# A change to a kernel

A Trainium2 kernel in Tile for eight cores. Each change is traced through the code before it is run; then its result is given, and at the end why.

## The inputs

From the reference program:

~~~python
kernel_name = 'mk_seq_postln_d1_jaxref_r4_cfb98f'
_drawn_inputs = setup_float32
def setup_float32(seed: int=0):
    np.random.seed(seed)
    _w = jnp.asarray
    def _L0_attn_setup():
        import jax, jax.numpy as jnp
        import numpy as np
        B, T, C = (8, 512, 256)
        key = jax.random.key(0)
        ks = jax.random.split(key, 5)
        s_in = 1.0 / np.sqrt(C)
        s3 = 1.0 / np.sqrt(3 * C)
        return {'x': jax.random.normal(ks[0], (B, T, C), dtype=jnp.float32), 'w_attn': jax.random.normal(ks[1], (C, 3 * C), dtype=jnp.float32) * s_in, 'b_attn': jnp.zeros((3 * C,), dtype=jnp.float32), 'w_proj': jax.random.normal(ks[2], (C, C), dtype=jnp.float32) * s_in, 'b_proj': jnp.zeros((C,), dtype=jnp.float32)}
    _L0_attn_in = _L0_attn_setup()
    def _L0_ffn_setup():
        import jax, jax.numpy as jnp
        import numpy as np
        CAPACITY_RATIO = 0.75
        key = jax.random.key(0)
        k1, k2, k3 = jax.random.split(key, 3)
        B, L, D = (4, 2048, 256)
        x = jax.random.normal(k1, (B, L, D), dtype=jnp.float32)
        w_router = jax.random.normal(k2, (D,), dtype=jnp.float32) * 0.02
        w_block = jax.random.normal(k3, (D, D), dtype=jnp.float32) * 0.02
        return {'x': x, 'w_router': w_router, 'w_block': w_block}
    _L0_ffn_in = _L0_ffn_setup()
    _d = {'L0_attn_x': _L0_attn_in['x'], 'L0_attn_w_attn': _L0_attn_in['w_attn'], 'L0_attn_b_attn': _L0_attn_in['b_attn'], 'L0_attn_w_proj': _L0_attn_in['w_proj'], 'L0_attn_b_proj': _L0_attn_in['b_proj'], 'L0_ffn_w_router': _L0_ffn_in['w_router'], 'L0_ffn_w_block': _L0_ffn_in['w_block']}
    _x0 = _d['L0_attn_x']
    _d['L0_attn_x'] = jax.random.normal(jax.random.fold_in(jax.random.key(0), 1), (2, 4096, 256), dtype=_x0.dtype)
    del _x0
    return _d
def setup_float32(seed=0):
    import zlib
    import numpy as np
    out = dict(_drawn_inputs(seed))
    spreads = {'L0_attn_b_attn': (0.0, 0.1), 'L0_attn_b_proj': (0.0, 0.1)}
    factors = {}
    for name, (base, spread) in spreads.items():
        noise = np.random.default_rng([zlib.crc32(name.encode()), seed]).standard_normal(out[name].shape)
        drawn = base * np.exp(spread * noise) if base else spread * noise
        out[name] = jnp.asarray(drawn.astype(out[name].dtype))
    for name, factor in factors.items():
        out[name] = (out[name] * factor).astype(out[name].dtype)
    return out
def setup_inputs():
    return {k: jnp.asarray(v).astype(jnp.bfloat16) for k, v in setup_float32(0).items()}
~~~

## The kernel

This version passes the check below.

~~~python
from concourse import mybir, bass
import concourse.tile as tile
from concourse.libnrt import PhysicalAddress, logical_to_physical_core_id
from concourse.kernels.custom_comms.operand import get_peer_info
F32 = mybir.dt.float32
BF = mybir.dt.bfloat16
I32 = mybir.dt.int32
A = mybir.AluOpType
AF = mybir.ActivationFunctionType
ET = mybir.EngineType
AX = mybir.AxisListType
GROUPS = [list(range(8))]
KSEL = 3072
NOUT = 4096 - KSEL
NT = (2, 4, 4)
EPS = 1e-5
VW = 260
GC = 0.044715
GK = 0.7978845608028654
SAFE = 55.0
def input_shard_spec():
    return {}
def _phys(arm, r):
    p = logical_to_physical_core_id(arm.logical - arm.logical % 8 + r, arm.node_id_4, trn_type="TRN2")
    return PhysicalAddress.from_phys(p, node_id=arm.node_id_4) if isinstance(p, int) else p
def kernel(tc, ins, outs):
    nc = tc.nc
    x = ins["L0_attn_x"]
    out = outs[0]
    w_attn, b_attn = ins["L0_attn_w_attn"], ins["L0_attn_b_attn"]
    w_proj, b_proj = ins["L0_attn_w_proj"], ins["L0_attn_b_proj"]
    w_r, w_b = ins["L0_ffn_w_router"], ins["L0_ffn_w_block"]
    V, S, G, T = nc.vector, nc.scalar, nc.gpsimd, nc.tensor
    with tc.sbuf_pool(name="const", bufs=1) as cp, \
            tc.sbuf_pool(name="pp", bufs=4) as pp, tc.sbuf_pool(name="cmp", bufs=12) as cmp_, tc.sbuf_pool(name="cmq", bufs=6) as cmq, \
            tc.sbuf_pool(name="wk", bufs=2) as wk, tc.sbuf_pool(name="w1", bufs=1) as w1, \
            tc.psum_pool(name="psS", bufs=3) as psS, \
            tc.psum_pool(name="psC", bufs=1) as psC, \
            tc.psum_pool(name="psA", bufs=2) as psA, \
            tc.psum_pool(name="psM", bufs=1) as psM, \
            tc.manual_schedule():
        pid = nc.sync.partition_id()
        wqk_in = cp.tile([128, 2, 512], BF, name="wqk_in")
        wv_in = cp.tile([128, 2, 256], BF, name="wv_in")
        wp = cp.tile([128, 2, 256], BF, name="wp")
        wblk = cp.tile([128, 2, 256], BF, name="wblk")
        bq = cp.tile([128, 2], BF, name="bq")
        bv = cp.tile([128, 2], BF, name="bv")
        bp = cp.tile([1, 256], BF, name="bp")
        wr = cp.tile([1, 256], BF, name="wr")
        xc = [cp.tile([128, 4, 256], BF, name=f"xc{b}") for b in range(2)]
        xo = [cp.tile([128, 4, 256], BF, name=f"xo{b}") for b in range(2)]
        wa3 = w_attn.rearrange("(h p) n -> p h n", p=128)
        xc_view = [x[b].rearrange("(g r p) c -> r p g c", g=4, r=8, p=128) for b in range(2)]
        xo_view = [x[b].rearrange("(g p r) c -> r p g c", g=4, p=128, r=8) for b in range(2)]
        def ld(t, view):
            nc.sync.dma_start(out=t[:], in_=view[bass.ds(pid, 1)].rearrange("r p g c -> p (r g) c"))
        S.dma_start(out=wqk_in[:], in_=wa3[:, :, 0:512])
        ld(xc[0], xc_view[0])
        ld(xo[0], xo_view[0])
        S.dma_start(out=wv_in[:], in_=wa3[:, :, 512:768])
        nc.sync.dma_start(out=wp[:], in_=w_proj.rearrange("(h p) n -> p h n", p=128))
        ld(xc[1], xc_view[1])
        S.dma_start(out=bq[:], in_=b_attn[0:256].rearrange("(h p) -> p h", p=128))
        S.dma_start(out=bv[:], in_=b_attn[512:768].rearrange("(h p) -> p h", p=128))
        ld(xo[1], xo_view[1])
        S.dma_start(out=bp[:], in_=b_proj.rearrange("(o n) -> o n", o=1))
        nc.sync.dma_start(out=wr[:], in_=w_r.rearrange("(o n) -> o n", o=1))
        nc.sync.dma_start(out=wblk[:], in_=w_b.rearrange("(h p) n -> p h n", p=128))
        onesb = cp.tile([128, 128], BF, name="onesb")
        V.memset(onesb[:], 1.0)
        ident = cp.tile([128, 128], BF, name="ident")
        G.affine_select(ident[:], onesb[:], [[-1, 128]], A.is_equal, 0.0, base=0, channel_multiplier=1)
        ones32 = cp.tile([128, 128], F32, name="ones32")
        V.memset(ones32[:], 1.0)
        halfb = cp.tile([128, 1], BF, name="halfb")
        V.memset(halfb[:], 0.5)
        pidv = V.partition_id()
        rtab = cp.tile([128, 8], F32, name="rtab")
        G.iota(rtab[:], [[1, 8]], base=0, channel_multiplier=0, allow_small_or_imprecise_dtypes=True)
        rcol = cp.tile([128, 1], F32, name="rcol")
        V.tensor_copy(rcol[:], rtab[:, bass.ds(pidv, 1)])
        ident32 = cp.tile([128, 128], F32, name="ident32")
        G.affine_select(ident32[:], ones32[:], [[-1, 128]], A.is_equal, 0.0, base=0, channel_multiplier=1)
        mhalf = cp.tile([128, 2], F32, name="mhalf")
        V.memset(mhalf[:], -0.5)
        PB = [cp.tile([128, 4, 128], BF, name=f"PB{i}") for i in range(2)]
        mio = w1.tile([128, 4, 64], F32, name="big2")
        G.iota(mio[:], [[-128, 4], [8, 64]], base=0, channel_multiplier=-1, allow_small_or_imprecise_dtypes=True)
        riota = cp.tile([128, 128], F32, name="riota")
        G.iota(riota[:], [[1, 128]], base=0, channel_multiplier=-8, allow_small_or_imprecise_dtypes=True)
        kio = {}
        for n in (2, 4):
            kio[n] = cp.tile([128, n], F32, name=f"kio{n}")
            G.iota(kio[n][:], [[1, n]], base=1, channel_multiplier=n, allow_small_or_imprecise_dtypes=True)
        phalf = cp.tile([128, 1], F32, name="phalf")
        G.memset(phalf[:], 0.5)
        lim = {}
        for n in (2, 4):
            lim[n] = cp.tile([128, n], F32, name=f"lim{n}")
            G.memset(lim[n][:, 0:n // 2], NOUT + 0.75)
            G.memset(lim[n][:, n // 2:n], 2.0 * (NOUT + 0.75) - 4096.0)
        gtab = cp.tile([128, 4], F32, name="gtab")
        G.iota(gtab[:], [[1024, 4]], base=0, channel_multiplier=0, allow_small_or_imprecise_dtypes=True)
        for t in PB:
            G.memset(t[:], 0.0)
        XT = [cp.tile([128, 4, 8, 256], BF, name=f"XT{b}") for b in range(2)]
        VX = [cp.tile([128, 4, 8, VW], BF, name=f"VX{b}") for b in range(2)]
        nmall = [cp.tile([128, 8, 1], F32, name=f"nmall{b}") for b in range(2)]
        vo = [cp.tile([128, 4, VW], BF, name=f"vo{b}") for b in range(2)]
        xcT = [cp.tile([128, 4, 2, 128], BF, name=f"xcT{b}") for b in range(2)]
        xoT = [cp.tile([128, 2, 512], BF, name=f"xoT{b}") for b in range(2)]
        GT = [cp.tile([128, 2, 512], BF, name=f"GT{b}") for b in range(2)]
        xn2 = cp.tile([128, 2, 4], F32, name="xn2")
        nm = cp.tile([128, 2], F32, name="nm")
        def xT(b, g, j, h):
            return XT[b][:, g, j, h * 128:(h + 1) * 128]
        slots = {"m": psM, "u": psM, "s": psS, "av": psA}
        def pt_(tag, shape, dt):
            return slots[tag].tile(shape, dt, name=tag)
        def evac(eng, o, i):
            V.tensor_copy(o, i) if eng == "v" else S.copy(o, i)
        def transp_c(b, gp, tag, eng):
            ps = pt_(tag, [128, 2, 2, 128], BF)
            for k in range(2):
                for h in range(2):
                    T.transpose(ps[:, k, h, :], xc[b][:, 2 * gp + k, h * 128:(h + 1) * 128], ident[:])
            evac(eng, xcT[b][:, 2 * gp:2 * gp + 2], ps[:])
        def transp_o(b, h, tag, eng):
            ps = pt_(tag, [128, 512], BF)
            for g in range(4):
                T.transpose(ps[:, g * 128:(g + 1) * 128], xo[b][:, g, h * 128:(h + 1) * 128], ident[:])
            evac(eng, xoT[b][:, h, :], ps[:])
        def make_G(b, ch, tag, eng):
            ps = pt_(tag, [128, 512], F32)
            for h in range(2):
                T.matmul(ps[:], wqk[:, h, ch * 128:(ch + 1) * 128], xoT[b][:, h, :], start=h == 0, stop=h == 1)
            if eng == "v":
                V.tensor_scalar(GT[b][:, ch, :], ps[:], gb[:, ch:ch + 1], None, A.add)
            else:
                S.activation(GT[b][:, ch, :], ps[:], AF.Identity, bias=gb[:, ch:ch + 1])
        def make_V(b, g, tag, eng):
            ps = pt_(tag, [128, 256], F32)
            for h in range(2):
                T.matmul(ps[:], xcT[b][:, g, h, :], wvp[:, h, :], start=h == 0, stop=False)
            T.matmul(ps[:], onesb[0:1, :], bias1[:], start=False, stop=True)
            evac(eng, vo[b][:, g, 0:256], ps[:])
        def norms(b, engs):
            for g in range(4):
                if engs[g] == "v":
                    junk = wk.tile([128, 256], BF, name="junk")
                    V.scalar_tensor_tensor(junk[:], xc[b][:, g, :], 1.0, xc[b][:, g, :], A.mult, A.mult, accum_out=xn2[:, b, g:g + 1])
                else:
                    junk = wk.tile([128, 256], F32, name="sq")
                    S.activation(junk[:], xc[b][:, g, :], AF.Square, accum_out=xn2[:, b, g:g + 1])
            V.tensor_reduce(nm[:, b:b + 1], xn2[:, b, :], axis=AX.X, op=A.max)
        def bcast(cc, k, dst, src, local=None):
            inc = cc.remote_dma_broadcast_einops(dst, src, remote_sem=cc.sems[k], local_sem=local, repeat="R p f -> S p R f")
            return (k, inc, dst)
        def send_xT(cc, k, b, g, local=None):
            return bcast(cc, k, XT[b][:, g], xcT[b][:, g, :, :].rearrange("p h n -> p (h n)"), local)
        def send_V(cc, k, b, g, local=None):
            return bcast(cc, k, VX[b][:, g], vo[b][:, g, :], local)
        def transpose_w(src, col0, tag, eng, name):
            t = pp.tile([128, 2, 256], BF, name="P")
            ps = pt_(tag, [128, 2, 256], BF)
            for dh in range(2):
                for ch in range(2):
                    T.transpose(ps[:, dh, ch * 128:(ch + 1) * 128], src[:, ch, col0 + dh * 128: col0 + dh * 128 + 128], ident[:])
            evac(eng, t[:], ps[:])
            return t
        def wprod(o, lT, r_, ch, tag, eng):
            ps = pt_(tag, [128, 256], F32)
            for dh in range(2):
                T.matmul(ps[:], lT[:, dh, ch * 128:(ch + 1) * 128], r_[:, dh, :], start=dh == 0, stop=dh == 1)
            evac(eng, o[:, ch, :], ps[:])
        ALL = [XT[0][:], VX[0][:], nmall[0][:], nmall[1][:]]
        mask = cp.tile([128, 4, 64], BF, name="mask")
        with tc.collective(replica_groups=GROUPS, shared_outs=ALL, sems=10) as cc:
            warm = psM.tile([128, 512], F32, name="m")
            for _ in range(26):
                T.matmul(warm[:, 0:128], onesb[:], onesb[:], start=True, stop=True)
            V.memset(vo[0][:, :, 256:VW], 1.0)
            V.memset(vo[1][:, :, 256:VW], 1.0)
            V.tensor_scalar(mask[:], mio[:], rcol[:, 0:1], 0.0, A.add, A.is_lt)
            V.tensor_scalar(mask[:], mask[:], -30000.0, None, A.mult)
            norms(0, "vvss")
            wqT = transpose_w(wqk_in, 0, "m", "v", "wqT")
            wkT = transpose_w(wqk_in, 256, "u", "s", "wkT")
            transp_c(0, 0, "av", "v")
            transp_c(0, 1, "av", "s")
            incs = [bcast(cc, 8, nmall[0][:], nm[:, 0:1])]
            incs.append(send_xT(cc, 0, 0, 0))
            incs.append(send_xT(cc, 1, 0, 1))
            wqk = cp.tile([128, 2, 256], BF, name="wqk")
            wprod(wqk, wqT, wkT, 0, "m", "v")
            wprod(wqk, wqT, wkT, 1, "u", "s")
            wvT = transpose_w(wv_in, 0, "s", "v", "wvT")
            gb = cp.tile([128, 2], F32, name="gb")
            ps = psS.tile([128, 2], F32, name="s")
            for ch in range(2):
                for dh in range(2):
                    T.matmul(ps[:, ch:ch + 1], wkT[:, dh, ch * 128:(ch + 1) * 128], bq[:, dh:dh + 1], start=dh == 0, stop=dh == 1)
            V.tensor_copy(gb[:], ps[:])
            transp_o(0, 0, "av", "v")
            transp_o(0, 1, "av", "s")
            ps = psM.tile([1, 256], F32, name="u")
            for dh in range(2):
                T.matmul(ps[:], bv[:, dh:dh + 1], wp[:, dh, :], start=dh == 0, stop=dh == 1)
            bias1 = cp.tile([1, 256], BF, name="bias1")
            V.tensor_tensor(bias1[:], ps[:], bp[:], A.add)
            wvp = cp.tile([128, 2, 256], BF, name="wvp")
            wprod(wvp, wvT, wp, 0, "m", "v")
            wprod(wvp, wvT, wp, 1, "u", "s")
            make_G(0, 0, "s", "v")
            make_G(0, 1, "s", "s")
            make_V(0, 0, "av", "v")
            make_V(0, 1, "av", "s")
            incs.append(send_V(cc, 4, 0, 0))
            incs.append(send_V(cc, 5, 0, 1))
            cat = [cp.tile([128, 2], F32, name=f"cat{b}") for b in range(2)]
            flags = [cp.tile([1, 1], I32, name=f"flag{b}") for b in range(2)]
            def g_norm(b):
                gsq = w1.tile([128, 2, 512], BF, name="big2")
                V.tensor_tensor(gsq[:], GT[b][:], GT[b][:], A.mult)
                yield
                ps = psM.tile([128, 4], F32, name="m")
                for g in range(4):
                    for h in range(2):
                        T.matmul(ps[:, g:g + 1], gsq[:, h, g * 128:(g + 1) * 128], onesb[:, 0:1], start=h == 0, stop=h == 1)
                V.tensor_reduce(cat[b][:, 0:1], ps[:], axis=AX.X, op=A.max)
                yield
            def x_norm(b):
                V.tensor_reduce(cat[b][:, 1:2], nmall[b][:, :, 0], axis=AX.X, op=A.max)
                yield
                ps = psM.tile([1, 2, 128], F32, name="m")
                for k in range(2):
                    T.matmul(ps[:, k, :], cat[b][:, k:k + 1], ident32[:], start=True, stop=True)
                xm = wk.tile([1, 2], F32, name="xm")
                V.tensor_reduce(xm[:], ps[:], axis=AX.X, op=A.max)
                V.tensor_scalar(flags[b][:], xm[:, 0:1], xm[:, 1:2], (SAFE * 16.0) ** 2, A.mult, A.is_gt)
                yield
            cc.wait_inc(cc.sems[8], incs[0][1], acquire=[nmall[0][:]])
            for _ in g_norm(0):
                pass
            for _ in x_norm(0):
                pass
            make_V(0, 2, "av", "s")
            make_V(0, 3, "av", "s")
            incs.append(send_xT(cc, 2, 0, 2))
            incs.append(send_V(cc, 6, 0, 2))
            incs.append(send_xT(cc, 3, 0, 3))
            incs.append(send_V(cc, 7, 0, 3))
            norms(1, "vvss")
            incs.append(bcast(cc, 9, nmall[1][:], nm[:, 1:2]))
            for k, inc, dst in incs[1:]:
                cc.wait_inc(cc.sems[k], inc, acquire=[dst])
        wrB = cp.tile([128, 256], F32, name="wrB")
        lo = cp.tile([128, 1], F32, name="lo")
        stp = cp.tile([128, len(NT)], F32, name="stp")
        def rows():
            wsum = cp.tile([1, 1], F32, name="wsum")
            wrc = cp.tile([1, 256], F32, name="wrc")
            V.tensor_reduce(wsum[:], wr[:], axis=AX.X, op=A.add)
            V.tensor_scalar(wsum[:], wsum[:], 1.0 / 256.0, None, A.mult)
            V.tensor_scalar(wrc[:], wr[:], wsum[:, 0:1], None, A.subtract)
            yield
            ps = psM.tile([128, 256], F32, name="m")
            T.matmul(ps[:], ones32[0:1, :], wrc[:], start=True, stop=True)
            S.copy(wrB[:], ps[:])
            yield
            junk = wk.tile([128, 256], BF, name="junk")
            wn = cp.tile([128, 1], F32, name="wn")
            V.scalar_tensor_tensor(junk[:], wrB[:], 1.0, wrB[:], A.mult, A.mult, accum_out=wn[:])
            G.tensor_tensor(wn[:], wn[:], phalf[:], A.pow)
            G.tensor_scalar(lo[:], wn[:], -16.05, None, A.mult)
            f = 2.0 * 16.05
            for k, n in enumerate(NT):
                f /= 128.0 * n
                G.tensor_scalar(stp[:, k:k + 1], wn[:], f, None, A.mult)
            yield
        def slow(b):
            ri3 = w1.tile([128, 8, 128], F32, name="big1")
            for R in range(8):
                V.tensor_scalar(ri3[:, R, :], riota[:], 128.0 * R, None, A.add)
            with tc.For_i(0, 4) as g:
                mo = wk.tile([128, 1], F32, name="mo")
                acc = w1.tile([128, 257], F32, name="acc")
                V.memset(mo[:], -1e30)
                V.memset(acc[:], 0.0)
                with tc.For_i(0, 4) as gp:
                    thr = wk.tile([128, 1], F32, name="thr")
                    V.tensor_tensor(thr[:], gtab[:, bass.ds(g, 1)], gtab[:, bass.ds(gp, 1)], A.subtract)
                    V.tensor_tensor(thr[:], thr[:], rcol[:], A.add)
                    am = w1.tile([128, 8, 128], F32, name="big2")
                    V.tensor_scalar(am[:], ri3[:], thr[:, 0:1], -1e30, A.is_gt, A.mult)
                    for hf in range(2):
                        ps = psS.tile([128, 4, 128], F32, name="s")
                        for h in range(2):
                            T.matmul(ps[:], GT[b][:, h, bass.ds(g * 128, 128)],
                                     XT[b][:, bass.ds(gp, 1), 4 * hf:4 * hf + 4, h * 128:(h + 1) * 128].rearrange("p o r n -> p (o r) n"),
                                     start=h == 0, stop=h == 1)
                        V.tensor_tensor(am[:, 4 * hf:4 * hf + 4, :], ps[:], am[:, 4 * hf:4 * hf + 4, :], A.add)
                    mn = wk.tile([128, 1], F32, name="mn")
                    V.tensor_reduce(mn[:], am[:], axis=AX.XY, op=A.max)
                    V.tensor_tensor(mn[:], mn[:], mo[:], A.max)
                    nmx = wk.tile([128, 1], F32, name="nmx")
                    V.tensor_scalar(nmx[:], mn[:], -1.0 / 16.0, None, A.mult)
                    al = wk.tile([128, 1], F32, name="al")
                    S.activation(al[:], mo[:], AF.Exp, bias=nmx[:, 0:1], scale=1.0 / 16.0)
                    V.tensor_copy(mo[:], mn[:])
                    Pr = w1.tile([128, 8, 128], BF, name="Pr")
                    S.activation(Pr[:], am[:], AF.Exp, bias=nmx[:, 0:1], scale=1.0 / 16.0)
                    pt = psM.tile([128, 8, 128], BF, name="m")
                    for R in range(8):
                        T.transpose(pt[:, R, :], Pr[:, R, :], ident[:])
                    Pk = w1.tile([128, 8, 128], BF, name="Pk")
                    V.tensor_copy(Pk[:], pt[:])
                    av = psA.tile([128, 512], F32, name="av")
                    for R in range(8):
                        T.matmul(av[:, 0:257], Pk[:, R, :], VX[b][:, bass.ds(gp, 1), R, 0:257].rearrange("p o n -> p (o n)"),
                                 start=R == 0, stop=R == 7, skip_group_check=True)
                    V.scalar_tensor_tensor(acc[:], acc[:], al[:, 0:1], av[:, 0:257], A.mult, A.add)
                rs_ = wk.tile([128, 1], F32, name="rDs")
                V.reciprocal(rs_[:], acc[:, 256:257])
                xbg = xo[b][:, bass.ds(g, 1), :].rearrange("p o n -> p (o n)")
                V.scalar_tensor_tensor(xbg, acc[:, 0:256], rs_[:, 0:1], xbg, A.mult, A.add)
            V.memset(GT[b][:], 0.0)
            V.memset(VX[b][:].rearrange("p g r n -> p (g r) n")[:, :, 0:256], 0.0)
        def guard(b):
            fv = nc.values_load(flags[b][0:1, 0:1], min_val=0, max_val=1)
            with tc.If(fv > 0):
                slow(b)
        def prep1():
            def alt():
                return "m" if ulock[0] else "u"
            yield from rows()
            transp_c(1, 0, "m", "v")
            transp_c(1, 1, alt(), "s")
            yield
            transp_o(1, 0, "m", "v")
            transp_o(1, 1, alt(), "s")
            yield
            make_V(1, 0, "m", "v")
            make_V(1, 1, alt(), "s")
            yield
            make_V(1, 2, "m", "v")
            make_V(1, 3, alt(), "s")
            yield
            make_G(1, 0, "m", "v")
            make_G(1, 1, alt(), "s")
            yield
            with tc.collective(replica_groups=GROUPS, shared_outs=[XT[1][:], VX[1][:]], sems=10) as cc:
                loc = cc.sems[9]
                inc = []
                for g in range(4):
                    inc += [send_xT(cc, g, 1, g, loc), send_V(cc, 4 + g, 1, g, loc)]
                for k, n_, dst in inc:
                    cc.wait_inc(cc.sems[k], n_, acquire=[dst])
            sent1.append((cc, loc, len(inc)))
            yield from g_norm(1)
            yield from x_norm(1)
        sent1 = []
        ulock = [False]
        rb = [[cp.tile([128, 8, 256], BF, name=f"rb{b}{g}") for g in range(4)] for b in range(2)]
        hh = [[cp.tile([128, 256], F32, name=f"hh{b}{g}") for g in range(4)] for b in range(2)]
        yu = [[cp.tile([128, 256], F32, name=f"yu{b}{g}") for g in range(4)] for b in range(2)]
        dz = hh
        row = [cp.tile([128, 512], F32, name=f"row{b}") for b in range(2)]
        SETS = [(0, 2), (2, 3), (3, 4)]
        sc0 = cp.tile([128, 4], F32, name="sc0")
        sc1 = [cp.tile([128, z - a], F32, name=f"sc1{k}") for k, (a, z) in enumerate(SETS)]
        sx = [cp.tile([128, 8, z - a], F32, name=f"sx{k}") for k, (a, z) in enumerate(SETS)]
        sel = [cp.tile([128, 4], F32, name=f"sel{b}") for b in range(2)]
        ffn_done = [0, 0]
        npb = [0]
        pcn = psC.tile([128, 4], F32, name="c")
        ncount = [0]
        r2s = [cp.tile([128, 4], F32, name=f"r2s{b}") for b in range(2)]
        rowd = [0, 0]
        def emit_S(grp):
            b, g, kind, gp, j0 = grp
            ps = psS.tile([128, 4, 128], F32, name="s")
            q0 = g * 128
            if kind == "B":
                P = PB[npb[0] % 2]
                npb[0] += 1
                for j in range(4):
                    for h in range(2):
                        T.matmul(ps[:, j, 0:64], xT(b, gp, j0 + j, h), GT[b][:, h, q0 + 64:q0 + 128], start=h == 0 and j == 0, stop=False, skip_group_check=True)
                T.matmul(ps[:, :, 0:64], ident[:], mask[:], start=False, stop=True, skip_group_check=True)
                S.activation(P[:, :, 64:128], ps[:, :, 0:64], AF.Exp, scale=1.0 / 16.0)
                return P
            P = pp.tile([128, 4, 128], BF, name="P")
            for j in range(4):
                for h in range(2):
                    T.matmul(ps[:, j, :], xT(b, gp, j0 + j, h), GT[b][:, h, q0:q0 + 128], start=h == 0 and j == 0, stop=kind == "F" and j == 3 and h == 1, skip_group_check=True)
            if kind == "A":
                T.matmul(ps[:, :, 0:64], ident[:], mask[:], start=False, stop=True, skip_group_check=True)
            S.activation(P[:], ps[:], AF.Exp, scale=1.0 / 16.0)
            return P
        avt = {}
        def emit_AV(grp, P, first, last):
            b, g, kind, gp, j0 = grp
            if first:
                avt[b, g] = psA.tile([128, 512], F32, name="av")
            for j in range(4):
                T.matmul(avt[b, g][:, 0:257], P[:, j, :], VX[b][:, gp, j0 + j, 0:257], start=first and j == 0, stop=last and j == 3, skip_group_check=True)
        gens = []
        def post(b, g):
            av = avt[b, g]
            e = [k for k, (a, z) in enumerate(SETS) if a <= g < z][0]
            scg = sc1[e][:, g - SETS[e][0]:g - SETS[e][0] + 1] if b else sc0[:, g:g + 1]
            rD = wk.tile([128, 1], F32, name="rD")
            V.reciprocal(rD[:], av[:, 256:257])
            h_ = hh[b][g]
            V.scalar_tensor_tensor(h_[:], av[:, 0:256], rD[:, 0:1], xo[b][:, g, :], A.mult, A.add)
            bs = wk.tile([128, 6], F32, name="bs")
            mv = wk.tile([128, 2], F32, name="mv")
            V.bn_stats(bs[:], h_[:])
            junk = wk.tile([128, 256], BF, name="junk")
            dot = wk.tile([128, 1], F32, name="dot")
            V.scalar_tensor_tensor(junk[:], h_[:], 1.0, wrB[:], A.mult, A.mult, accum_out=dot[:])
            V.bn_aggr(mv[:], bs[:])
            vv = wk.tile([128, 2], F32, name="vv")
            V.tensor_scalar(vv[:, 0:1], mv[:, 1:2], EPS, None, A.add)
            V.tensor_scalar(vv[:, 1:2], mv[:, 1:2], (4.0 + EPS) / 4.0, EPS * EPS / 4.0, A.mult, A.add)
            rp = wk.tile([128, 2], F32, name="rp")
            nb = wk.tile([128, 2], F32, name="nb")
            G.tensor_tensor(rp[:], vv[:], mhalf[:], A.pow)
            G.tensor_tensor(scg, dot[:], rp[:, 0:1], A.mult)
            if b and g == SETS[e][1] - 1:
                gens.append(exch(e))
            elif not b and g == 3:
                gens.append(search())
            G.tensor_scalar(nb[:], rp[:], mv[:, 0:1], -1.0, A.mult, A.mult)
            r2 = r2s[b][:, g:g + 1]
            G.tensor_scalar(r2, rp[:, 0:1], 2.0, None, A.mult)
            yield
            yield
            yield
            x1b = wk.tile([128, 256], BF, name="x1b")
            S.activation(x1b[:], h_[:], AF.Identity, bias=nb[:, 0:1], scale=rp[:, 0:1])
            G.tensor_scalar(yu[b][g][:], h_[:], rp[:, 1:2], nb[:, 1:2], A.mult, A.add)
            yield
            yield
            pr = psM.tile([128, 128], F32, name="m")
            T.matmul(pr[:], scg.to_broadcast([128, 128]), ident32[:], start=True, stop=True)
            S.copy(row[b][:, g * 128:(g + 1) * 128], pr[:])
            rowd[b] += 1
            yield
            pt = psM.tile([128, 2, 128], BF, name="m")
            for h in range(2):
                T.transpose(pt[:, h, :], x1b[:, h * 128:(h + 1) * 128], ident[:])
            x1T = wk.tile([128, 2, 128], BF, name="x1T")
            V.tensor_copy(x1T[:], pt[:])
            yield
            yield
            while ulock[0]:
                yield
            ulock[0] = True
            u = psM.tile([128, 256], F32, name="u")
            for h in range(2):
                T.matmul(u[:], x1T[:, h, :], wblk[:, h, :], start=h == 0, stop=h == 1)
            sq = wk.tile([128, 256], F32, name="sq")
            S.activation(sq[:], u[:], AF.Square)
            yield
            V.scalar_tensor_tensor(sq[:], sq[:], 1.0 / GC, u[:], A.add, A.mult)
            yield
            th = sq
            S.activation(th[:], sq[:], AF.Tanh, scale=GK * GC)
            yield
            V.scalar_tensor_tensor(th[:], th[:], 1.0, u[:], A.add, A.mult)
            ulock[0] = False
            z = wk.tile([128, 256], F32, name="z")
            V.scalar_tensor_tensor(z[:], h_[:], r2, th[:], A.mult, A.add)
            bs2 = wk.tile([128, 6], F32, name="bs2")
            mv2 = wk.tile([128, 2], F32, name="mv2")
            V.bn_stats(bs2[:], z[:])
            V.bn_aggr(mv2[:], bs2[:])
            rz = wk.tile([128, 1], F32, name="rz")
            nz = wk.tile([128, 1], F32, name="nz")
            G.tensor_scalar(rz[:], mv2[:, 1:2], 4.0 * EPS, None, A.add)
            G.tensor_tensor(rz[:], rz[:], mhalf[:, 0:1], A.pow)
            G.tensor_scalar(nz[:], rz[:], mv2[:, 0:1], -1.0, A.mult, A.mult)
            yield
            yield
            yield
            ys = z
            S.activation(ys[:], z[:], AF.Identity, bias=nz[:, 0:1], scale=rz[:, 0:1])
            G.tensor_tensor(dz[b][g][:], ys[:], yu[b][g][:], A.subtract)
            ffn_done[b] += 1
        def drain1():
            if sent1:
                c1, loc, n = sent1.pop()
                c1.wait_inc(loc, n * nc.gpsimd.remote_dma_broadcast_local_sem_inc, acquire_for_writing=[xcT[1][:], vo[1][:]], block_collective=True)
        def search():
            while rowd[0] < 4:
                yield
            drain1()
            for k, n in enumerate(NT):
                st = stp[:, k:k + 1]
                thr = wk.tile([128, 4], F32, name="thr4")
                V.tensor_scalar(thr[:, 0:n], kio[n][:], st, lo[:, 0:1], A.mult, A.add)
                cl = wk.tile([128, 4], F32, name="cl")
                for c in range(n):
                    if c < n // 2:
                        cm = cmp_.tile([128, 512], BF, name="cmv")
                        V.tensor_scalar(cm[:], row[0][:], thr[:, c:c + 1], 0.0, A.is_lt, A.add, accum_out=cl[:, c:c + 1])
                    else:
                        cm = cmq.tile([128, 512], BF, name="cms")
                        S.activation(cm[:], row[0][:], AF.Sign, bias=thr[:, c:c + 1], scale=-1.0, accum_out=cl[:, c:c + 1])
                    if c % 2 == n // 2 - 1:
                        yield
                ca = cp.tile([128, 8, n], F32, name=f"ca{k}")
                with tc.collective(replica_groups=GROUPS, shared_outs=[ca[:]], sems=1) as cc:
                    inc = cc.remote_dma_broadcast_einops(ca[:], cl[:, 0:n], remote_sem=cc.sems[0], repeat="R p f -> S p R f")
                    cc.wait_inc(cc.sems[0], inc, acquire=[ca[:]])
                yield
                yield
                yield
                tot = wk.tile([128, 4], F32, name="tot")
                V.tensor_reduce(tot[:, 0:n], ca[:].rearrange("p r n -> p n r"), axis=AX.X, op=A.add)
                ok = wk.tile([128, 4], BF, name="ok")
                V.tensor_tensor(ok[:, 0:n], tot[:, 0:n], lim[n][:], A.is_lt)
                yield
                ps = psM.tile([128, 1], F32, name="m")
                for c in range(n):
                    T.matmul(ps[:], onesb[:], ok[:, c:c + 1], start=c == 0, stop=c == n - 1)
                V.scalar_tensor_tensor(lo[:], ps[:], st, lo[:], A.mult, A.add)
            V.tensor_scalar(sel[0][:], sc0[:], lo[:, 0:1], None, A.is_ge)
            while ffn_done[0] < 4:
                yield
            with tc.collective(replica_groups=GROUPS, shared_outs=[t[:] for t in rb[0]], sems=4, stream="send0") as cc:
                deliver(cc, cc.sems, 0)
            search_done[0] = True
        def deliver(cc, sems, b):
            ov = out[b].rearrange("(g p r) c -> g p r c", g=4, p=128)
            for g in range(4):
                V.scalar_tensor_tensor(rb[b][g][:, 0, :], dz[b][g][:], sel[b][:, g:g + 1], yu[b][g][:], A.mult, A.add)
            for arm in tc.SwitchCoreId([ET.Pool, ET.SP]):
                me = arm.logical % 8
                root = _phys(arm, 0)
                if me:
                    p = get_peer_info(arm.pa, root)
                    for g in range(4):
                        cc.remote_dma(rb[b][g][:, me], rb[b][g][:, 0], remote_sem=sems[g], pid=p.peer_pid,
                                      routing_id=p.peer_routing_id, dma_engine_mask=p.peer_dma_mask)
                else:
                    n = sum(bin(get_peer_info(_phys(arm, r), root).peer_dma_mask).count("1") for r in range(1, 8))
                    cc.wait_entry_barrier(synchronizes=[t[:] for t in rb[b]])
                    for g in range(4):
                        cc.wait_inc(sems[g], n, acquire=[rb[b][g][:]])
                        nc.sync.dma_start(out=ov[g], in_=rb[b][g][:])
        nhalf = [0.0] * 4
        def count(cms):
            for cm, w, lo_, hi_, k in cms:
                for i in range(k):
                    for n in range(lo_, hi_):
                        o = (i * (hi_ - lo_) + n - lo_) * 128
                        T.matmul(pcn[:, n:n + 1], cm[:, o:o + 128], w[:, 0:1], start=ncount[0] == 0, stop=True, skip_group_check=True)
                        ncount[0] += 1
        def cmp_cols(eng, e, c, k, lo_, hi_):
            sxe = sx[e][:].rearrange("p r n -> p (r n)")
            cm = (cmq if eng == "s" else cmp_).tile([128, 512], BF, name="cms" if eng == "s" else "cmv")
            w = (hi_ - lo_) * 128
            src = row[1][:, lo_ * 128:hi_ * 128]
            if eng == "s":
                S.activation(cm[:, 0:w], src, AF.Sign, bias=sxe[:, c:c + 1], scale=-1.0)
                for n in range(lo_, hi_):
                    nhalf[n] += 64.0
            elif k == 1:
                V.tensor_scalar(cm[:, 0:w], src, sxe[:, c:c + 1], None, A.is_lt)
            else:
                V.tensor_tensor(cm[:, 0:k * w].rearrange("p (k n) -> p k n", k=k), src[:, None, :].broadcast_to([128, k, w]),
                                sxe[:, c:c + k][:, :, None].broadcast_to([128, k, w]), A.is_lt)
            return (cm, halfb if eng == "s" else onesb, lo_, hi_, k)
        def compare(e, lo_, hi_, per, lag):
            pend = [None] * lag
            left = 8 * (SETS[e][1] - SETS[e][0])
            c = 0
            while c < left or any(pend):
                nxt = []
                done = pend.pop(0)
                if done:
                    count(done)
                for eng in per:
                    k = min(4 if eng == "t" else 1, left - c)
                    if k:
                        nxt.append(cmp_cols(eng, e, c, k, lo_, hi_))
                        c += k
                pend.append(nxt)
                yield
        set_done = [False] * 3
        def exch(e):
            drain1()
            last = e == 2
            if last:
                while not search_done[0]:
                    yield
            if not last:
                with tc.collective(replica_groups=GROUPS, shared_outs=[sx[e][:]], sems=1) as cc:
                    swap(cc, e)
                yield
                yield
                yield from ranks(e)
                return
            with tc.collective(replica_groups=GROUPS, shared_outs=[sx[e][:]] + [t[:] for t in rb[1]], sems=5, stream="send1") as cc:
                swap(cc, e)
                yield
                yield
                yield from ranks(e)
                while ffn_done[1] < 4:
                    yield
                for n in range(4):
                    V.tensor_scalar(sel[1][:, n:n + 1], pcn[:, n:n + 1], KSEL - 0.25 - nhalf[n], None, A.is_lt)
                deliver(cc, cc.sems[1:], 1)
        def swap(cc, e):
            inc = cc.remote_dma_broadcast_einops(sx[e][:], sc1[e][:], remote_sem=cc.sems[0], repeat="R p f -> S p R f")
            cc.wait_inc(cc.sems[0], inc, acquire=[sx[e][:]])
        def ranks(e):
            a, z = SETS[e]
            last = e == 2
            while rowd[1] < z:
                yield
            for p in range(e):
                while not set_done[p]:
                    yield
                yield from compare(p, a, z, ["t", "s", "s"], 3)
            if not last:
                yield
            yield from compare(e, 0, z, ["v"] * 5 + ["s"] * 3 if last else ["v", "v", "s"], 1 if last else 3)
            set_done[e] = True
        search_done = [False]
        def advance():
            for gen in list(gens):
                try:
                    next(gen)
                except StopIteration:
                    gens.remove(gen)
        groups = []
        for b in range(2):
            for g in range(4):
                groups += [(b, g, "A", g, 0), (b, g, "B", g, 4)] + [(b, g, "F", gp, j0) for gp in range(g) for j0 in (0, 4)]
        pend = []
        def run_AV():
            pg, pP, first, last = pend.pop(0)
            emit_AV(pg, pP, first, last)
            if last:
                gens.append(post(pg[0], pg[1]))
            advance()
        gens.append(prep1())
        for k, grp in enumerate(groups):
            if k == 0:
                guard(0)
            elif k == 19:
                guard(1)
            if len(pend) == 2:
                run_AV()
            P = emit_S(grp)
            pend.append((grp, P, k == 0 or groups[k - 1][:2] != grp[:2], k + 1 == len(groups) or groups[k + 1][:2] != grp[:2]))
        while pend:
            run_AV()
        while gens:
            advance()
~~~

## The check

Each version is built for the chip and then run in the instruction-level simulator with its race detector on. The run must end, and the outputs must be finite and agree with the reference within bounds. A version can fail by a data race, a semaphore race, a deadlock, NaN or inf, wrong values, a read of memory that it has not written, or a refusal by the build. The simulator fills memory that was never written with NaN and refuses most reads of bytes that still belong to an earlier tile. Tile gives a tile its slot at its first write; tiles of one tag take their slots in the order in which the code first writes them, while other ready work may be reordered; a deadlock over slots is found when the kernel is built. The race detector takes semaphore waits and drains, with what follows from them, as order. Queue order serves between TensorE's matmuls and transposes, except in the row-tile case below; on another engine it does not order a compute instruction's write after an earlier compute instruction's read, whatever the distance. It also counts as data races, when nothing orders them, two engines on one PSUM bank and 32-partition quadrant, reads included; two matmuls from different row tiles of one tiling mode into one bank and quadrant; and two Pool instructions in which different Q7 cores both read or both write the same 16 partitions, the cores being counted from each operand's start partition. A wait on an engine's compute instruction covers its earlier compute instructions. Most reads of SBUF or PSUM bytes last written under another tensor's name are refused, padding included.

## Change 1, to the kernel above

~~~diff
--- before.py
+++ after.py
@@ -264,7 +264,6 @@
             V.tensor_reduce(wsum[:], wr[:], axis=AX.X, op=A.add)
             V.tensor_scalar(wsum[:], wsum[:], 1.0 / 256.0, None, A.mult)
             V.tensor_scalar(wrc[:], wr[:], wsum[:, 0:1], None, A.subtract)
-            yield
             ps = psM.tile([128, 256], F32, name="m")
             T.matmul(ps[:], ones32[0:1, :], wrc[:], start=True, stop=True)
             S.copy(wrB[:], ps[:])
@@ -439,15 +438,14 @@
             yield
             yield
             yield
+            pr = psM.tile([128, 128], F32, name="m")
+            T.matmul(pr[:], scg.to_broadcast([128, 128]), ident32[:], start=True, stop=True)
             x1b = wk.tile([128, 256], BF, name="x1b")
             S.activation(x1b[:], h_[:], AF.Identity, bias=nb[:, 0:1], scale=rp[:, 0:1])
-            G.tensor_scalar(yu[b][g][:], h_[:], rp[:, 1:2], nb[:, 1:2], A.mult, A.add)
-            yield
-            yield
-            pr = psM.tile([128, 128], F32, name="m")
-            T.matmul(pr[:], scg.to_broadcast([128, 128]), ident32[:], start=True, stop=True)
             S.copy(row[b][:, g * 128:(g + 1) * 128], pr[:])
             rowd[b] += 1
+            G.tensor_scalar(yu[b][g][:], h_[:], rp[:, 1:2], nb[:, 1:2], A.mult, A.add)
+            yield
             yield
             pt = psM.tile([128, 2, 128], BF, name="m")
             for h in range(2):
@@ -497,7 +495,6 @@
         def search():
             while rowd[0] < 4:
                 yield
-            drain1()
             for k, n in enumerate(NT):
                 st = stp[:, k:k + 1]
                 thr = wk.tile([128, 4], F32, name="thr4")
@@ -510,12 +507,9 @@
                     else:
                         cm = cmq.tile([128, 512], BF, name="cms")
                         S.activation(cm[:], row[0][:], AF.Sign, bias=thr[:, c:c + 1], scale=-1.0, accum_out=cl[:, c:c + 1])
-                    if c % 2 == n // 2 - 1:
-                        yield
-                ca = cp.tile([128, 8, n], F32, name=f"ca{k}")
-                with tc.collective(replica_groups=GROUPS, shared_outs=[ca[:]], sems=1) as cc:
-                    inc = cc.remote_dma_broadcast_einops(ca[:], cl[:, 0:n], remote_sem=cc.sems[0], repeat="R p f -> S p R f")
-                    cc.wait_inc(cc.sems[0], inc, acquire=[ca[:]])
+                yield
+                ca = cas[k]
+                swap(k, ca[:], cl[:, 0:n])
                 yield
                 yield
                 yield
@@ -531,10 +525,11 @@
             V.tensor_scalar(sel[0][:], sc0[:], lo[:, 0:1], None, A.is_ge)
             while ffn_done[0] < 4:
                 yield
-            with tc.collective(replica_groups=GROUPS, shared_outs=[t[:] for t in rb[0]], sems=4, stream="send0") as cc:
-                deliver(cc, cc.sems, 0)
-            search_done[0] = True
-        def deliver(cc, sems, b):
+            while not swapped[0]:
+                yield
+            deliver(0)
+        def deliver(b):
+            cc, sems = late[0], late[0].sems[6 + 4 * b:10 + 4 * b]
             ov = out[b].rearrange("(g p r) c -> g p r c", g=4, p=128)
             for g in range(4):
                 V.scalar_tensor_tensor(rb[b][g][:, 0, :], dz[b][g][:], sel[b][:, g:g + 1], yu[b][g][:], A.mult, A.add)
@@ -593,31 +588,21 @@
                 yield
         set_done = [False] * 3
         def exch(e):
-            drain1()
-            last = e == 2
-            if last:
-                while not search_done[0]:
-                    yield
-            if not last:
-                with tc.collective(replica_groups=GROUPS, shared_outs=[sx[e][:]], sems=1) as cc:
-                    swap(cc, e)
-                yield
-                yield
-                yield from ranks(e)
-                return
-            with tc.collective(replica_groups=GROUPS, shared_outs=[sx[e][:]] + [t[:] for t in rb[1]], sems=5, stream="send1") as cc:
-                swap(cc, e)
-                yield
-                yield
-                yield from ranks(e)
+            swap(3 + e, sx[e][:], sc1[e][:])
+            swapped[0] = e == 2
+            yield
+            yield
+            yield from ranks(e)
+            if e == 2:
                 while ffn_done[1] < 4:
                     yield
                 for n in range(4):
                     V.tensor_scalar(sel[1][:, n:n + 1], pcn[:, n:n + 1], KSEL - 0.25 - nhalf[n], None, A.is_lt)
-                deliver(cc, cc.sems[1:], 1)
-        def swap(cc, e):
-            inc = cc.remote_dma_broadcast_einops(sx[e][:], sc1[e][:], remote_sem=cc.sems[0], repeat="R p f -> S p R f")
-            cc.wait_inc(cc.sems[0], inc, acquire=[sx[e][:]])
+                deliver(1)
+        def swap(k, dst, src):
+            cc = late[0]
+            inc = cc.remote_dma_broadcast_einops(dst, src, remote_sem=cc.sems[k], repeat="R p f -> S p R f")
+            cc.wait_inc(cc.sems[k], inc, acquire=[dst])
         def ranks(e):
             a, z = SETS[e]
             last = e == 2
@@ -631,13 +616,16 @@
                 yield
             yield from compare(e, 0, z, ["v"] * 5 + ["s"] * 3 if last else ["v", "v", "s"], 1 if last else 3)
             set_done[e] = True
-        search_done = [False]
+        swapped = [False]
+        late = [None]
+        cas = [cp.tile([128, 8, n], F32, name=f"ca{k}") for k, n in enumerate(NT)]
         def advance():
             for gen in list(gens):
                 try:
                     next(gen)
                 except StopIteration:
                     gens.remove(gen)
+        KG = 19
         groups = []
         for b in range(2):
             for g in range(4):
@@ -647,19 +635,26 @@
             pg, pP, first, last = pend.pop(0)
             emit_AV(pg, pP, first, last)
             if last:
-                gens.append(post(pg[0], pg[1]))
+                gens.insert(0, post(pg[0], pg[1]))
             advance()
         gens.append(prep1())
-        for k, grp in enumerate(groups):
-            if k == 0:
-                guard(0)
-            elif k == 19:
-                guard(1)
+        def step(k):
+            grp = groups[k]
             if len(pend) == 2:
                 run_AV()
             P = emit_S(grp)
             pend.append((grp, P, k == 0 or groups[k - 1][:2] != grp[:2], k + 1 == len(groups) or groups[k + 1][:2] != grp[:2]))
-        while pend:
-            run_AV()
-        while gens:
-            advance()
+        guard(0)
+        for k in range(KG):
+            step(k)
+        guard(1)
+        drain1()
+        outs_late = [t[:] for t in cas + sx + rb[0] + rb[1]]
+        with tc.collective(replica_groups=GROUPS, shared_outs=outs_late, sems=14) as cc:
+            late[0] = cc
+            for k in range(KG, len(groups)):
+                step(k)
+            while pend:
+                run_AV()
+            while gens:
+                advance()
~~~

### Trace

1. Hunks in order.
- `rows()` loses its first `yield`, so `wrB` is emitted one advance earlier (psM "m").
- `post`: `pr`, `S.copy(row...)` and `rowd` move up to `x1b`; the `yu` op follows, with one yield fewer.
- `search` loses `drain1()`, yields once per probe round, and uses `cas[k]` and `swap(k, ...)`. Its tail waits on `swapped` and calls `deliver(0)`.
- `deliver` takes semaphores `6 + 4*b` to `9 + 4*b` of `late[0]`.
- `exch` is flattened, and `swap` takes a semaphore index.
- New names are `swapped`, `late`, `cas` and `KG`; `search_done` goes.
- `run_AV` inserts posts at the front of `gens`.
- The main loop splits at 19, drains, and opens one collective with `sems=14`.

2. Group indices. Batch 0 has 2+4+6+8 = 20 groups, as does batch 1. Last groups are 1, 5, 11, 19, 21, 25, 31 and 39. A group's AV runs two steps later, so posts start at steps 3, 7, 13, 21, 23, 27 and 33, and the last in `while pend`. The first advance is at step 2.

3. Does `post(0,0)` read `wrB` before it is written, now that it sits ahead of `prep1`? Step 2 advances only `prep1`, through `S.copy(wrB[:], ps[:])`, as the yield before it is gone. Step 3 runs `post(0,0)` first, with `wrB` already emitted. The removed yield is what makes the new order right. `lo` and `stp` come at step 3, and `search` cannot start before step 22.

4. Is `prep1` past its collective when `guard(1)` and `drain1()` run after step 18? Its advances are: 1 and 2 in rows, 3 transp_c, 4 transp_o, 5 and 6 make_V, 7 make_G. Advance 8 (step 9) runs the collective, appends to `sent1`, and emits `gsq`. Advances 9, 10 and 11 (to step 12) end with `V.tensor_scalar(flags[b][:], ...)`. Steps 2 to 18 give 17 advances, so `flags[1]` is written and `sent1` holds one entry. `drain1()` therefore waits for all 8 local completions before the late collective opens. The removed calls in `search` and `exch` leave nothing undrained.

5. Can `swap` run with `late[0]` still None? `search` is appended by `post(0,3)` at step 21 and first advanced at step 22; `exch(0)` follows from step 27. `late[0] = cc` is set before step 19. The last `while gens` loop lies inside the `with`, so no user outlives it.

6. Semaphores: `cas` use 0, 1, 2; `sx` use 3, 4, 5; `deliver(0)` slices 6:10 and `deliver(1)` 10:14. That is 14, each awaited for one purpose, so increments of one swap cannot meet the wait of another. The old late collectives asked for 3+4+2+5 = 14 as well. Shared outputs `cas + sx + rb[0] + rb[1]` cover every destination. Each swap lands in its own tile, so no received buffer is overwritten by a later round.

7. Can the generators wait on one another for ever? `exch(0)` and `exch(1)` set `swapped[0]` False; `exch(2)`, appended last, sets it True after its swap and no later write clears it. `search` waits for it after `ffn_done[0]`. `exch(2)` no longer waits for `search`. It waits for `rowd[1]`, `set_done[0]`, `set_done[1]` and `ffn_done[1]`, none of which depends on `search`. All cores emit the same order of swaps, so every awaited send has been issued at the matching point. The root waits in `deliver(0)` for sends the others issue at the same place.

8. Front insertion and the psM "u" lock. `post` takes the lock seven advances after its start (3+2+2) and holds it for three more. `post(0,3)` holds it in steps 28 to 31. `post(1,0)` wants it at 30 and, being earlier in the list, gets it at 32, to 35; `post(1,1)` at 36. No second "u" tile is first written under a held lock. `x1T` with two slots: those of (0,3), (1,0), (1,1) are written at 26, 28 and 32. The first was read at 28, so the third finds a slot. `rp`, `nb` and `x1b` die within a few advances of their post, and starts are at least two steps apart. With `rp` written at 21 and 23, the next is at 27, after the reads at 24 and 26. `z` lives three advances, with locks four apart.

9. `prep1` in its new place: steps 4 to 8 use "m" and `alt()`. `post(0,0)` takes the lock at step 10, after these have evacuated. Every "m" tile is evacuated in the advance that writes it, `pr` included.

10. Moved `pr`: `scg` and `ident32` are float32 in SBUF and the output is float32 in PSUM, as before. `scg` was written by Pool three advances earlier. `S.copy` now sits right behind `x1b`, which waits for `nb` from Pool; Pool's write of that `nb` has no wait on this `x1b` or this `S.copy`, so no cycle arises.

11. Source reuse: `cl` has two slots and three rounds; round 2 rewrites the slot that round 0 sent, now within one open collective. Does anything order that write after the send's reads at every peer? VectorE reaches round 2 only after `lo` is updated from `ca1`, behind `cc.wait_inc(cc.sems[k], inc, acquire=[dst])` for all senders. Each peer's round 1 send uses `thr` from `lo`, which came from its own `ca0`, behind its wait for round 0, this core's piece included. So round 0's data landed everywhere before round 2 writes. How the builder frees a source without `local_sem` inside an open collective is not printed; that is left open.

12. `rb` slot 0 is written by VectorE inside the collective, while remote writes hit only slots 1 to 7 at the root. `wait_entry_barrier` now occurs twice in one collective, for `rb[0]` then `rb[1]`. Its printed lines show no limit on that, and its body is not printed.

13. `pcn`: only the first count has `start=True`. Later columns find clear bits and overwrite, then accumulate, as the Trainium skill states for a group sharing a bank. The order among sets can change, yet sums do not. `sel[1]` is read after `ranks(2)`, which waits for both earlier sets.

14. Weighing: every traced read has an earlier write, semaphores are distinct, and no cycle was found. The riskiest new access is the rewrite of `cl` in round 2, ordered by the `wait_inc` of round 1 through the peers' dependence on round 0. What remains is unseen builder behaviour over that slot and the second entry barrier; a deadlock would be the likely form. The forecast is a pass.

Verdict before the run: it passes the check (chance of passing: 70 in 100).

### Result

The version passed the check.

## Why change 1 passed

A near version read memory that it had not written, or went out of bounds:

~~~text
concourse.bass_interp.WorkerFailure: Worker process crashed during simulation: 2 (exit code 1), 3 (exit code 1), 4 (exit code 1), 5 (exit code 1), 6 (exit code 1), 7 (exit code 1)
Worker 2 raised RuntimeError: Attempt to read data for sbuf tensor wrB_407 (id: 74) accessed memory that's uninitialized
(The other workers' errors are in this exception's `raised`, and on stderr.)
~~~

From that version to this one:

~~~diff
--- before.py
+++ after.py
@@ -265,5 +265,4 @@
             V.tensor_scalar(wsum[:], wsum[:], 1.0 / 256.0, None, A.mult)
             V.tensor_scalar(wrc[:], wr[:], wsum[:, 0:1], None, A.subtract)
-            yield
             ps = psM.tile([128, 256], F32, name="m")
             T.matmul(ps[:], ones32[0:1, :], wrc[:], start=True, stop=True)
~~~

Putting new posts at the front of the list changes who runs first: `gens.insert(0, post(pg[0], pg[1]))` makes a post's opening part run before `prep1`, which contains `rows()`.

That opening part reads `wrB` in `V.scalar_tensor_tensor(junk[:], h_[:], 1.0, wrB[:], ...)`. Its only writer is `S.copy(wrB[:], ps[:])` in `rows()`. `run_AV` first runs at step 2 and advances `prep1` alone. At step 3 it finishes group 1, inserts `post(0,0)` and advances that first.

With the `yield` before `ps` removed, the step 2 advance already carries `rows()` through the copy, so the write precedes the read in code order.

The near version keeps that `yield`. Its step 2 advance stops after `wrc`, `post(0,0)` then reads `wrB`, and the message names it: "Attempt to read data for sbuf tensor wrB_407 (id: 74) accessed memory that's uninitialized".

The passing kernel before the change kept the same `yield` safely, because `gens.append(post(...))` left `prep1` ahead of every post, so the copy came first within step 3.

The rule, from the code and the message, is that a generator's place in `gens` and its yields fix the order of emission, and a read emitted before its only write finds unwritten memory.

On a chip. No chip run of this version is shown, and a pass in the simulator leaves that open.

The trace in hindsight. The forecast was right. Step 3 decided it: it traced `post(0,0)` at step 3 against `rows()` at step 2 and named the removed `yield` as the cause of the right order, which the near run confirms.

Step 1 is false where it says `search` "yields once per probe round": a round holds five yields, one after the comparisons, three after `swap`, and one before the matmuls. Nothing later rested on it.

Steps 11 and 12 left builder behaviour open: how the `cl` source is freed and two uses of `wait_entry_barrier` in one collective. The pass settles both for the build and simulator only. Step 14 ranked the `cl` rewrite as the riskiest access; the near run shows that `wrB` was the closer one.

To carry over. When a change moves a new generator to the front of a list advanced in turn, find the advance that emits the first write of each tile it reads, and count the yields before that write.
